# A change to a kernel

A Trainium2 kernel in Tile for eight cores. Each change is traced through the code before it is run; then its result is given, and at the end why.

## The inputs

From the reference program:

~~~python
kernel_name = 'mk_vit_tower_cls_d1_tok_img1024_r4_0a2d14'
~~~

The reference program's inputs, by name, type and shape, before any split over the cores:

~~~text
x: bfloat16 [64, 3, 96, 96]
cls_tok: bfloat16 [1, 1, 256]
L0_tok_W: bfloat16 [256, 768]
L0_tok_b: bfloat16 [256]
L0_attn_W_key: bfloat16 [256, 256]
L0_attn_W_query: bfloat16 [256, 256]
L0_attn_W_value: bfloat16 [256, 256]
L0_attn_W_proj: bfloat16 [256, 256]
L0_ffn_weight: bfloat16 [256, 256]
L0_ffn_bias: bfloat16 [256]
~~~

## The kernel

This version passes the check below.

~~~python
import contextlib
import ml_dtypes
import numpy as np
from concourse import bass_isa
import concourse.tile as tile
from concourse import mybir
from concourse import replica_groups as rg
F32 = mybir.dt.float32
BF16 = mybir.dt.bfloat16
OP = mybir.AluOpType
ACT = mybir.ActivationFunctionType
AX = mybir.AxisListType
REDMAX = bass_isa.ReduceOp.max
GROUPS = [list(range(8))]
T = 37
NT = 8 * T
H = NT // 2
SIZES = (72, 112, 112)
START = (0, 72, 184)
U = 112
def input_shard_spec():
    return {"x": (("core_a", "core_b", "hbm"), None, None, None)}
def _consts():
    import jax.numpy as jnp
    d = 128
    w = jnp.power(10000.0 * jnp.ones(d, dtype=jnp.float32), 2.0 * jnp.arange(d, dtype=jnp.float32) / d)
    pos = np.asarray(jnp.stack([jnp.sin(w), jnp.cos(w)], axis=1).reshape(-1), dtype=np.float32)
    pos = np.concatenate([pos - pos.mean(), pos.mean(keepdims=True)])
    hi = pos.astype(ml_dtypes.bfloat16)
    lo = (pos - hi.astype(np.float32)).astype(ml_dtypes.bfloat16)
    cls = (np.arange(NT) % T) == 0
    ind = np.stack([~cls / 256.0, cls / 256.0, ~cls * 1.0, ~cls * 1.0]).astype(ml_dtypes.bfloat16)
    return np.stack([hi, lo]), ind
def _peer(arm):
    me = arm.logical
    root = rg.logical_to_physical_core_id(me - me % 8, arm.node_id_4)
    peer = rg.CoreAddress.from_physical(root)
    mask = rg.get_dma_mask_from_physical(arm.pa.phys, root)
    return peer.pnc, peer.rid, mask
def kernel(tc: tile.TileContext, ins: dict, outs: list) -> None:
    nc = tc.nc
    cpos, cind = _consts()
    cdram = (nc.inline_tensor(cpos, name="kpos"), nc.inline_tensor(cind, name="kind"))
    with tc.sbuf_pool(name="sb", bufs=1) as sb, tc.psum_pool(name="ps", bufs=1) as pool:
        n = [0]
        def ps(shape, dt, name, bank):
            n[0] += 1
            return pool.tile(shape, dt, name=f"{name}_{n[0]}", tag=f"{name}_{n[0]}", offset=2048 * bank)
        every = sb.tile([128, 64], F32, name="every")
        G = sb.tile([U, 7, 3, 256], BF16, name="G")
        every2 = sb.tile([128, 64], F32, name="every2")
        G2 = sb.tile([U, 8, 768], BF16, name="G2")
        with tc.manual_schedule(), contextlib.ExitStack() as stack:
            def collective():
                return stack.enter_context(tc.collective(replica_groups=GROUPS, shared_outs=[every[:], G[:], every2[:], G2[:]], sems=9))
            _main(tc, nc, ins, outs[0], cdram, sb, ps, every, G, every2, G2, collective)
def _main(tc, nc, ins, out, cdram, sb, ps, every, G, every2, G2, collective):
    v, s, g, pe, sy = nc.vector, nc.scalar, nc.gpsimd, nc.tensor, nc.sync
    x = ins["x"]
    W = sb.tile([128, 2, 768], BF16, name="W")
    xs = sb.tile([96, 3, 768], BF16, name="xs")
    def load_x(eng, c):
        eng.dma_start(out=xs[:, c, :], in_=x[:, c, :, :].rearrange("n h w -> n (h w)").rearrange("n (k f) -> n k f", f=768))
    def wtile(name):
        return sb.tile([128, 2, 256], BF16, name="t_" + name)
    wn = {}
    def load_w(eng, name):
        t = sb.tile([128, 2, 256], BF16, name="n_" + name)
        eng.dma_start(out=t[:], in_=ins[name][:, :].rearrange("(h p) c -> p h c", p=128))
        wn[name] = t
    s.preload_act_table_set("natural_log_exp_and_others")
    sy.dma_start(out=W[:], in_=ins["L0_tok_W"][:, :].rearrange("(h p) d -> p h d", p=128))
    load_x(s, 0)
    load_x(sy, 1)
    load_x(s, 2)
    wkT, wqT, wvT = wtile("wk"), wtile("wq"), wtile("wv")
    def load_t(eng, t, name):
        eng.dma_start_transpose(out=t[:], in_=ins[name][:, :])
    load_w(sy, "L0_ffn_weight")
    load_t(sy, wkT, "L0_attn_W_key")
    load_w(sy, "L0_attn_W_proj")
    load_t(sy, wqT, "L0_attn_W_query")
    load_t(sy, wvT, "L0_attn_W_value")
    ind = sb.tile([4, NT], BF16, name="ind")
    crow = sb.tile([4, 257], BF16, name="crow")
    s.dma_start(out=crow[2:4], in_=cdram[0][:, :])
    s.dma_start(out=ind[:], in_=cdram[1][:, :])
    warm = sb.tile([128, 128], BF16, name="warm")
    v.memset(warm[:], 0.0)
    identf = sb.tile([128, 128], F32, name="identf")
    v.memset(identf[:], 0.0)
    rb = sb.tile([2, 256], BF16, name="rb")
    mb = sb.tile([2, 256], BF16, name="mb")
    v.memset(mb[:], 1.0)
    g.dma_start(out=rb[0:1], in_=ins["L0_tok_b"][:].rearrange("(o c) -> o c", o=1))
    g.dma_start(out=rb[1:2], in_=ins["cls_tok"][0, :, :])
    g.affine_select(out=identf[:], in_=identf[:], pattern=[[1, 128]], compare_op=OP.not_equal, fill=1.0, base=0, channel_multiplier=-1)
    g.dma_start(out=mb[1:2], in_=ins["L0_ffn_bias"][:].rearrange("(o c) -> o c", o=1))
    pwarm = ps([128, 512], F32, "pwarm", 7)
    many = warm[:].rearrange("p (o c) -> p o c", o=1).to_broadcast([128, 4, 128])
    for k in range(13):
        pe.matmul(pwarm[:, 0:256], warm[:], many[:, 0:2], start=True, stop=True)
    cmat = sb.tile([128, 2, 256], BF16, name="cmat")
    v.memset(cmat[:], -1.0 / 256.0)
    ones = sb.tile([128, 128], BF16, name="ones")
    v.memset(ones[:], 1.0 / 256.0)
    ident = sb.tile([128, 128], BF16, name="ident")
    v.tensor_copy(out=ident[:], in_=identf[:])
    for kt in range(2):
        v.tensor_scalar(out=cmat[:, kt, kt * 128 : kt * 128 + 128], in0=identf[:], scalar1=-1.0 / 256.0, scalar2=None, op0=OP.add)
    par = sb.tile([128, 2], F32, name="par")
    for r in range(2):
        v.tensor_reduce(out=par[:, r : r + 1], in_=identf[:].rearrange("p (h r d) -> p r h d", r=2, d=16)[:, r], axis=AX.XY, op=OP.add)
    epsc = sb.tile([128, 1], F32, name="epsc")
    sel = sb.tile([128, 2, 64], BF16, name="sel")
    mrow = sb.tile([128, 8, T], BF16, name="mrow")
    onesblk = sb.tile([128, 32], BF16, name="onesblk")
    vblk = sb.tile([128, 8, 8, 32], BF16, name="vblk")
    dT = sb.tile([128, 2, 300], BF16, name="dT")
    sq = sb.tile([128, 2, NT], BF16, name="sq")
    xn = [sb.tile([128, 2, H + 27], BF16, name=f"xn{i}") for i in range(2)]
    km = [sb.tile([128, 2, 4, 2, 64], BF16, name=f"km{i}") for i in range(2)]
    qT = [sb.tile([128, 2, H], BF16, name=f"qT{i}") for i in range(2)]
    OT = sb.tile([128, 300, 2], BF16, name="OT")
    mean = sb.tile([2, 300], BF16, name="mean")
    xq = sb.tile([128, 3, 2, U], BF16, name="xq")
    am = sb.tile([128, 8], F32, name="am")
    am0 = sb.tile([U, 3], F32, name="am0")
    ob = sb.tile([U, 3, 256], BF16, name="ob")
    span = sb.tile([128, 6], F32, name="span")
    wa0 = sb.tile([128, 1], F32, name="wa0")
    wa = sb.tile([128, 4], F32, name="wa")
    g.memset(epsc[:], 1e-5)
    g.memset(mrow[:], 0.0)
    g.affine_select(out=mrow[0:64], in_=mrow[0:64], pattern=[[0, 8], [1, T]], compare_op=OP.is_ge, fill=-1e30, base=0, channel_multiplier=-1)
    g.tensor_copy(out=mrow[64:128], in_=mrow[0:64])
    def pool_rest():
        g.memset(am[:], -448.0 * 2**20)
        g.memset(am0[:, 0:1], 1e-3)
        g.memset(span[:], 0.0)
        for r in range(2):
            g.tensor_copy(out=sel[0:64, r, :], in_=identf[0:64, 0:64])
            g.tensor_copy(out=sel[64:128, r, :], in_=identf[64:128, 64:128])
        g.partition_all_reduce(wa[:, 0:1], wa0[:], channels=128, reduce_op=REDMAX)
        for i in range(2):
            g.memset(xn[i][:, :, H:], 0.0)
            g.memset(km[i][:].rearrange("p h n r k -> p (h n r) k")[:, :, T:64], 0.0)
        g.memset(OT[:, NT:], 0.0)
        g.memset(vblk[:], 0.0)
        g.memset(onesblk[:], 0.0)
        g.memset(onesblk[0:64, 0:16], 2.0**-8)
        g.memset(onesblk[64:128, 16:32], 2.0**-8)
        g.memset(mean[:], 1.0)
        g.memset(ob[:], 0.0)
    xr = sb.tile([96, 3, 6, 128], BF16, name="xr")
    xT = sb.tile([128, 3, 6, 96], BF16, name="xT")
    wT = sb.tile([128, 6, 256], BF16, name="wT")
    Wv = W[:].rearrange("p h (a k c) -> p h c a k", a=2, c=3)
    def copy(eng, dst, src):
        eng.copy(out=dst, in_=src) if eng is s else eng.tensor_copy(out=dst, in_=src)
    def reorder(c):
        v.tensor_copy(
            out=xr[:, c].rearrange("p w (h q) -> p w h q", h=8),
            in_=xs[:, c, :].rearrange("p (h w q) -> p w h q", h=8, w=6),
        )
    def xprep(c, eng):
        px = ps([128, 6, 96], BF16, "px", 4 + c)
        for w in range(6):
            pe.transpose(out=px[:, w, :], in_=xr[:, c, w], identity=ident[0:96, 0:96])
        copy(eng, xT[:, c], px[:])
    wpm = sb.tile([128, 8], BF16, name="wpm")
    nm = sb.tile([128, 6], F32, name="nm")
    def wmeans():
        p = ps([128, 6], F32, "pcw", 0)
        for q in range(6):
            for kt in range(2):
                pe.matmul(p[:, q : q + 1], Wv[:, kt, q // 2, q % 2, :], ones[:, 0:1], start=(kt == 0), stop=(kt == 1))
        return p
    pws = {}
    def wprep(c):
        pw = ps([128, 2, 256], BF16, "pw", 1 + c)
        for a in range(2):
            for kt in range(2):
                pe.transpose(out=pw[:, a, kt * 128 : kt * 128 + 128], in_=Wv[:, kt, c, a, :], identity=ident[:])
        pws[c] = pw
    def wcopy(q, eng):
        if eng is s:
            s.activation(out=wT[:, q, :], in_=pws[q // 2][:, q % 2], func=ACT.Identity, bias=nm[:, q : q + 1])
        else:
            v.tensor_scalar(out=wT[:, q, :], in0=pws[q // 2][:, q % 2], scalar1=nm[:, q : q + 1], scalar2=None, op0=OP.add)
    def tpose(t, name, bank):
        p = ps([128, 2, 256], BF16, "p_" + name, bank)
        for kt in range(2):
            for hf in range(2):
                pe.transpose(out=p[:, kt, hf * 128 : hf * 128 + 128], in_=t[:, hf, kt * 128 : kt * 128 + 128], identity=ident[:])
        return p
    wpc = wtile("wpc")
    wn_f = wn["L0_ffn_weight"]
    msum = sb.tile([2, 1], F32, name="msum")
    def patch(c, dst, lhs, nh, first=False, parts=(0, 1)):
        for a in parts:
            q = 2 * c + a
            rhs = xT[:, c].rearrange("p w (nh a) -> p a nh w", a=2)[:, a, nh]
            for k, (d, l) in enumerate(zip(dst, lhs(q))):
                pe.matmul(d, l, rhs, start=(first and a == 0 and k == 0), stop=(q == 5), skip_group_check=True)
    def inner(p):
        return p.rearrange("p (n t) -> p n t", t=T)[:, :, 1:T]
    pcw = wmeans()
    reorder(0)
    wprep(0)
    v.tensor_scalar(out=nm[:], in0=pcw[:], scalar1=-1.0, scalar2=None, op0=OP.mult)
    v.tensor_copy(out=wpm[:, 2:8], in_=pcw[:])
    wcopy(0, s)
    wcopy(1, s)
    reorder(1)
    v.tensor_reduce(out=msum[:], in_=rb[:], axis=AX.X, op=OP.add)
    reorder(2)
    wprep(1)
    wcopy(2, s)
    wcopy(3, s)
    v.tensor_scalar(out=crow[0:2, 0:256], in0=rb[:], scalar1=256.0, scalar2=msum[:], op0=OP.mult, op1=OP.subtract)
    xprep(0, v)
    v.tensor_copy(out=crow[0:2, 256:257], in_=msum[:])
    xprep(1, v)
    wprep(2)
    wcopy(4, s)
    wcopy(5, s)
    xprep(2, v)
    v.tensor_reduce(out=wa0[:], in_=wn_f[:], axis=AX.XY, op=OP.max, apply_absolute_value=True)
    v.tensor_scalar(out=wa0[:], in0=wa0[:], scalar1=1.0, scalar2=None, op0=OP.max)
    pool_rest()
    cc = collective()
    wp = wn["L0_attn_W_proj"]
    cut = (slice(0, H), slice(H, NT))
    rs = sb.tile([128, NT], F32, name="rs")
    pd = [ps([128, 2, 256], F32, "pd", i) for i in range(2)]
    def patch_d(c, i, parts=(0, 1)):
        dst = [inner(pd[i][:, hf, 0:H]) for hf in range(2)]
        patch(c, dst, lambda q: [wT[:, q, hf * 128 : hf * 128 + 128] for hf in range(2)], slice(24 * i, 24 * i + 24), c == 0, parts)
    def rows(dst, lhs, c, first):
        pe.matmul(dst, lhs, ind[:, c], start=first, stop=False, skip_group_check=True)
    def rows_d(i):
        for hf in range(2):
            rows(pd[i][:, hf, 0:H], crow[:, hf * 128 : hf * 128 + 128], cut[i], False)
    pvar = {}
    def square1(i):
        if i == 0:
            s.activation(out=sq[:, :, cut[i]], in_=pd[i][:, :, 0:H], func=ACT.Square)
        else:
            v.tensor_tensor(out=sq[:, :, cut[i]], in0=dT[:, :, cut[i]], in1=dT[:, :, cut[i]], op=OP.mult)
    def variance(i, bank):
        pvar[i] = ps([128, 256], F32, "pvar", bank)
        for kt in range(2):
            pe.matmul(pvar[i][:, 0:H], ones[:], sq[:, kt, cut[i]], start=(kt == 0), stop=(kt == 1))
    def rstd(i):
        s.activation(out=rs[:, cut[i]], in_=pvar[i][:, 0:H], func=ACT.Ln, bias=epsc[:])
        s.activation(out=rs[:, cut[i]], in_=rs[:, cut[i]], func=ACT.Exp, scale=-0.5)
    def rowsave(i, eng):
        copy(eng, dT[:, :, cut[i]], pd[i][:, :, 0:H])
    def normal(i):
        c = cut[i]
        v.tensor_tensor(out=xn[i][:, :, 0:H], in0=dT[:, :, c], in1=rs[:, c].rearrange("p (o c) -> p o c", o=1).to_broadcast([128, 2, H]), op=OP.mult)
    def qk(w, i, name, bank):
        p = ps([128, 2, H], F32, name, bank)
        for hf in range(2):
            for kt in range(2):
                pe.matmul(p[:, hf, :], w[:, kt, hf * 128 : hf * 128 + 128], xn[i][:, kt, 0:H], start=(kt == 0), stop=(kt == 1))
        return p
    def kevac(p, i, r, eng):
        src = p[:].rearrange("p h (n t) -> p h n t", t=T)
        dst = km[i][:, :, :, r, 0:T]
        m = par[:, r : r + 1]
        if eng is s:
            s.activation(out=dst, in_=src, func=ACT.Copy, scale=m)
        else:
            v.tensor_scalar(out=dst, in0=src, scalar1=m, scalar2=None, op0=OP.mult)
    def qevac(p, i):
        v.tensor_copy(out=qT[i][:], in_=p[:])
    pv = {}
    def vmat(i, bank, n0, n1):
        if n0 == 0:
            pv[i] = ps([128, 4, 128], F32, "pv", bank)
        for n in range(n0, n1):
            for kt in range(2):
                for r in range(2):
                    pe.matmul(pv[i][64 * r : 64 * r + 64, n, :], xn[i][:, kt, n * T : n * T + 64], wvT[:, kt].rearrange("p (h r d) -> p r h d", r=2, d=16)[:, r], start=(kt == 0), stop=(kt == 1), skip_group_check=True)
    def vevac(i):
        for r in range(2):
            rows = slice(64 * r, 64 * r + 64)
            dst = vblk[rows, 4 * i : 4 * i + 4, :, 16 * r : 16 * r + 16].rearrange("p n h d -> p (n h) d")
            v.tensor_copy(out=dst, in_=pv[i][rows].rearrange("p n (h d) -> p (n h) d", d=16))
    E = [[sb.tile([128, 4, 2, 2, T], BF16, name=f"E{i}{b}") for b in range(2)] for i in range(2)]
    rec = sb.tile([128, 2, 4, 2, T], F32, name="rec")
    pS, pD, pO = {}, {}, {}
    def masks(i, b, bank):
        pS[i, b] = ps([128, 2, 512], F32, "pS", bank)
        for j in range(2):
            k = slice(64 * j, 64 * j + 64)
            pe.matmul(pS[i, b][:, j, 0:NT], sel[k].rearrange("p a k -> p (a k)"), mrow[k].rearrange("p a q -> p (a q)"), start=True, stop=False, skip_group_check=True)
    def scores(i):
        for n in range(4):
            for hf in range(2):
                for b in range(2):
                    for j in range(2):
                        r = slice(32 * (2 * b + j), 32 * (2 * b + j) + 32)
                        pe.matmul(
                            pS[i, b][:, j, (n * 2 + hf) * T : (n * 2 + hf) * T + T],
                            km[i][r, hf, n].rearrange("p r k -> p (r k)"), qT[i][r, hf, n * T : n * T + T],
                            start=False, stop=True, skip_group_check=True,
                        )
    def exps(i, b):
        s.activation(
            out=E[i][b][:].rearrange("p n j h q -> p j n (h q)"),
            in_=pS[i, b][:, :, 0:NT].rearrange("p j (n c) -> p j n c", n=4), func=ACT.Exp, scale=1.0 / 1024.0,
        )
    def denominators(i):
        for j in range(4):
            pe.matmul(pD[i][32 * j : 32 * j + 32, 0:NT], onesblk[:], E[i][j // 2][:, :, j % 2].rearrange("p n h q -> p n (h q)"), start=True, stop=True)
    def values(i):
        for n in range(4):
            for hf in range(2):
                for j in range(4):
                    pe.matmul(
                        pO[i][32 * j : 32 * j + 32, (n * 2 + hf) * T : (n * 2 + hf) * T + T],
                        vblk[:, 4 * i + n, 4 * hf + j, :], E[i][j // 2][:, n, j % 2, hf, :], start=True, stop=True,
                    )
    def rlog(i):
        s.activation(out=rec[:, i].rearrange("p n h q -> p (n h q)"), in_=pD[i][:, 0:NT], func=ACT.Ln)
    def rexp(i):
        r = rec[:, i].rearrange("p n h q -> p (n h q)")
        s.activation(out=r, in_=r, func=ACT.Exp, scale=-1.0)
    def least(i):
        v.tensor_reduce(out=span[:, 3 + i : 4 + i], in_=rec[:, i].rearrange("p n h q -> p (n h q)"), axis=AX.X, op=OP.max)
    def normalise(i, n0, n1):
        v.tensor_tensor(
            out=OT[:, i * H + n0 * T : i * H + n1 * T, :].rearrange("p (n q) h -> p n h q", q=T),
            in0=pO[i][:, 0:NT].rearrange("p (n h q) -> p n h q", n=4, h=2)[:, n0:n1], in1=rec[:, i, n0:n1], op=OP.mult,
        )
    R4, GRID = 1.0 + 2.0**-20, 1.5 * 2**14
    wn8 = sb.tile([128, 2, 256], BF16, name="wn8")
    wb = sb.tile([128, 2, 256], F32, name="wb")
    wr = sb.tile([128, 2, 256], F32, name="wr")
    tok = [slice(a, a + m) for a, m in zip(START, SIZES)]
    pd2 = [None] * 3
    def carry(u, bank):
        pd2[u] = ps([SIZES[u], 512], F32, "pd2", bank)
        for kt in range(2):
            pe.matmul(pd2[u][:, 0:256], dT[:, kt, tok[u]], cmat[:, kt, :], start=(kt == 0), stop=False)
    def project(u):
        for kt in range(2):
            pe.matmul(pd2[u][:, 0:256], OT[:, tok[u], kt], wpc[:, kt, :], start=False, stop=(kt == 1))
    def fill(k, bank, cols=512):
        p = ps([128, 512], F32, "pidle", bank)
        for _ in range(k):
            pe.matmul(p[:, 0 : cols // 128 * 128], warm[:], many[:, 0 : cols // 128], start=True, stop=True)
    pms = []
    def means_x(bank):
        pm = ps([1, 512], F32, "pm", bank)
        pms.append(pm)
        rows(pm[:, 0:NT], crow[:, 256:257], slice(0, NT), True)
        for c in range(3):
            patch(c, [inner(pm[:, 0:NT])], lambda q: [wpm[:, 2 + q : 3 + q]], slice(0, 48))
    def means_o():
        for kt in range(2):
            pe.matmul(pms[0][:, 0:NT], wpm[:, kt : kt + 1], OT[:, 0:NT, kt], start=False, stop=(kt == 1), skip_group_check=True)
    patch_d(0, 0)
    patch_d(0, 1)
    patch_d(1, 0)
    rows_d(0)
    patch_d(2, 0)
    rows_d(1)
    patch_d(1, 1)
    square1(0)
    rowsave(0, s)
    patch_d(2, 1, (0,))
    variance(0, 2)
    patch_d(2, 1, (1,))
    rowsave(1, v)
    square1(1)
    masks(0, 0, 6)
    pc = ps([128, 2, 256], F32, "pc", 0)
    for kt in range(2):
        for hf in range(2):
            pe.matmul(pc[:, kt, :], wp[:, hf, kt * 128 : kt * 128 + 128], cmat[:, hf, :], start=(hf == 0), stop=(hf == 1))
    variance(1, 3)
    pfb = ps([128, 4], F32, "pfb", 2)
    for kt in range(2):
        for hf in range(2):
            pe.matmul(pfb[:, kt : kt + 1], wp[:, hf, kt * 128 : kt * 128 + 128], ones[:, 0:1], start=(hf == 0), stop=(hf == 1))
    for i in range(2):
        rstd(i)
    normal(0)
    v.reciprocal(out=wa[:, 1:2], in_=wa[:, 0:1])
    v.tensor_scalar(out=am[:, 7:8], in0=wa[:, 0:1], scalar1=448.0**-2, scalar2=None, op0=OP.mult)
    def centred(kt):
        v.tensor_scalar(out=wpc[:, kt], in0=pc[:, kt], scalar1=2.0**-16, scalar2=None, op0=OP.mult)
    v.tensor_scalar(out=wpm[:, 0:2], in0=pfb[:, 0:2], scalar1=2.0**-16, scalar2=None, op0=OP.mult)
    v.tensor_scalar(out=wpc[:], in0=pc[:], scalar1=2.0**-16, scalar2=None, op0=OP.mult)
    normal(1)
    masks(0, 1, 4)
    pkA = qk(wkT, 0, "pk", 1)
    pqA = qk(wqT, 0, "pq", 3)
    kevac(pkA, 0, 0, s)
    kevac(pkA, 0, 1, s)
    qevac(pqA, 0)
    v.tensor_scalar(out=wb[:], in0=wn_f[:], scalar1=wa[:, 1:2], scalar2=448.0 * 2**20, op0=OP.mult, op1=OP.mult)
    vmat(0, 2, 0, 3)
    pkB = []
    for hf, bank in enumerate((0, 1)):
        pkB.append(ps([128, H], F32, "pk", bank))
        for kt in range(2):
            pe.matmul(pkB[hf][:], wkT[:, kt, hf * 128 : hf * 128 + 128], xn[1][:, kt, 0:H], start=(kt == 0), stop=(kt == 1))
    for r in range(2):
        s.activation(out=km[1][:, 0, :, r, 0:T], in_=pkB[0][:].rearrange("p (n t) -> p n t", t=T), func=ACT.Copy, scale=par[:, r : r + 1])
    v.tensor_tensor(
        out=km[1][:, 1, :, :, 0:T], in0=pkB[1][:].rearrange("p (n o t) -> p n o t", t=T, o=1).to_broadcast([128, 4, 2, T]),
        in1=par[:].rearrange("p (a r b) -> p a r b", a=1, b=1).to_broadcast([128, 4, 2, T]), op=OP.mult,
    )
    scores(0)
    pqB = ps([128, 2, H], F32, "pq", 3)
    for hf in range(2):
        for kt in range(2):
            pe.matmul(pqB[:, hf, :], wqT[:, kt, hf * 128 : hf * 128 + 128], xn[1][:, kt, 0:H], start=(kt == 0), stop=(kt == 1))
    vmat(0, 2, 3, 4)
    exps(0, 0)
    exps(0, 1)
    qevac(pqB, 1)
    masks(1, 0, 0)
    masks(1, 1, 6)
    scores(1)
    exps(1, 0)
    exps(1, 1)
    vevac(0)
    vmat(1, 3, 0, 4)
    pD[0] = ps([128, 512], F32, "pD", 5)
    denominators(0)
    vevac(1)
    pO[0] = ps([128, 512], F32, "pO", 1)
    values(0)
    pD[1] = ps([128, 512], F32, "pD", 0)
    denominators(1)
    rlog(0)
    rexp(0)
    rlog(1)
    rexp(1)
    carry(0, 4)
    carry(1, 2)
    pO[1] = ps([128, 512], F32, "pO", 7)
    values(1)
    normalise(0, 0, 4)
    project(0)
    carry(2, 6)
    least(0)
    normalise(1, 0, 1)
    normalise(1, 1, 4)
    least(1)
    project(1)
    project(2)
    means_x(3)
    def square(u):
        s.activation(out=junk[0 : SIZES[u], u], in_=pd2[u][:, 0:256], func=ACT.Square, accum_out=span[0 : SIZES[u], u : u + 1])
    def peak(u):
        v.tensor_reduce(out=am0[0 : SIZES[u], u : u + 1], in_=pd2[u][:, 0:256], axis=AX.X, op=OP.max, apply_absolute_value=True)
    junk = sb.tile([U, 3, 256], BF16, name="junk")
    for u in range(3):
        square(u)
        peak(u)
    v.tensor_reduce(out=span[:, 5:6], in_=span[:, 0:5], axis=AX.X, op=OP.add)
    r2 = sb.tile([U, 4, 3], F32, name="r2")
    def inverse(step):
        if step == 0:
            v.reciprocal(out=r2[:, 3], in_=am0[:])
            s.activation(out=r2[:, 0], in_=span[0:U, 0:3], func=ACT.Ln, scale=1.0 / 256.0, bias=epsc[0:U])
            s.activation(out=r2[:, 1], in_=r2[:, 0], func=ACT.Exp, scale=0.5)
            s.activation(out=r2[:, 2], in_=r2[:, 0], func=ACT.Exp, scale=-0.5)
        else:
            v.scalar_tensor_tensor(out=am[0:U, 0:3], in0=r2[:, 3], scalar=-448.0 * 2**20, in1=r2[:, 1], op0=OP.mult, op1=OP.mult)
            v.scalar_tensor_tensor(out=am[0:U, 4:7], in0=am0[:], scalar=am[0:U, 7:8], in1=r2[:, 2], op0=OP.mult, op1=OP.mult)
    inverse(0)
    v.tensor_scalar(out=am[:, 3:4], in0=span[:, 5:6], scalar1=1e26, scalar2=0.5, op0=OP.is_lt, op1=OP.is_lt)
    inverse(1)
    v.scalar_tensor_tensor(out=wr[:], in0=wb[:], scalar=R4, in1=wb[:], op0=OP.mult, op1=OP.subtract)
    v.tensor_scalar(out=wn8[:], in0=wr[:], scalar1=GRID, scalar2=GRID, op0=OP.add, op1=OP.subtract)
    mine = sb.tile([128, 8], F32, name="mine")
    g.partition_all_reduce(mine[:], am[:], channels=128, reduce_op=REDMAX)
    inc = cc.remote_dma_broadcast_einops(every[:], mine[:], remote_sem=cc.sems[0], repeat="R p f -> S p (R f)")
    cc.wait_inc(cc.sems[0], inc, acquire=[every[:]])
    xh = sb.tile([U, 3, 256], BF16, name="xh")
    pxh = [ps([128, 2, 512], BF16, "pxh", b) for b in (0, 1)]
    def restore(u):
        pe.matmul(pd2[u][:, 0:256], mean[:, tok[u]], mb[:], start=False, stop=True, skip_group_check=True)
    def hat(u):
        s.activation(out=xh[0 : SIZES[u], u], in_=pd2[u][:, 0:256], func=ACT.Copy, scale=r2[0 : SIZES[u], 2, u : u + 1])
    def flip(u):
        for hf in range(2):
            pe.transpose(out=pxh[u > 0][:, hf, max(u - 1, 0) * U : max(u - 1, 0) * U + SIZES[u]], in_=xh[0 : SIZES[u], u, hf * 128 : hf * 128 + 128], identity=ident[0 : SIZES[u], 0 : SIZES[u]])
    means_o()
    for u in range(3):
        hat(u)
        flip(u)
        if u < 2:
            fill(1, 7)
    pwf = [tpose(wn8, "wf", 5)]
    fill(1, 7)
    copy(s, mean[0:1, 0:NT], pms.pop()[:, 0:NT])
    for u in range(3):
        restore(u)
    fill(1, 7, 416)
    xa = sb.tile([128, 4], F32, name="xa")
    qb = sb.tile([128, 3, 2, U], F32, name="qb")
    qr = sb.tile([128, 3, 2, U], F32, name="qr")
    wqs = sb.tile([128, 2, 256], BF16, name="wqs")
    def scales(src):
        v.tensor_reduce(out=xa[:, 1:2], in_=src[:, :, 4:8], axis=AX.XY, op=OP.max)
        v.tensor_reduce(out=xa[:, 0:1], in_=src[:, :, 0:3], axis=AX.XY, op=OP.max)
    def blow(u, eng):
        src = pxh[u > 0][:, :, max(u - 1, 0) * U : max(u - 1, 0) * U + SIZES[u]]
        if eng is s:
            s.activation(out=qb[:, u, :, 0 : SIZES[u]], in_=src, func=ACT.Copy, scale=xa[:, 0:1])
        else:
            v.tensor_scalar(out=qb[:, u, :, 0 : SIZES[u]], in0=src, scalar1=xa[:, 0:1], scalar2=None, op0=OP.mult)
    def grid(u):
        v.scalar_tensor_tensor(out=qr[:, u, :, 0 : SIZES[u]], in0=qb[:, u, :, 0 : SIZES[u]], scalar=-R4, in1=qb[:, u, :, 0 : SIZES[u]], op0=OP.mult, op1=OP.add)
        v.tensor_scalar(out=xq[:, u, :, 0 : SIZES[u]], in0=qr[:, u, :, 0 : SIZES[u]], scalar1=GRID, scalar2=GRID, op0=OP.add, op1=OP.subtract)
    def ffn(u):
        for kt in range(2):
            pe.matmul(pd2[u][:, 0:256], xq[:, u, kt, 0 : SIZES[u]], wqs[:, kt, :], start=False, stop=(kt == 1), skip_group_check=True)
    def weigh():
        s.activation(out=wqs[:], in_=pwf[-1][:], func=ACT.Copy, scale=xa[:, 1:2])
    redo = sb.tile([128, 1], mybir.dt.int32, name="redo")
    every8 = every[:].rearrange("p (r f) -> p r f", f=8)
    scales(every8)
    blow(0, v)
    weigh()
    blow(1, s)
    blow(2, s)
    for u in range(3):
        grid(u)
        ffn(u)
    v.tensor_reduce(out=redo[:], in_=every8[:, :, 3], axis=AX.X, op=OP.max)
    copy(s, ob[0 : SIZES[0], 0], pd2[0][:, 0:256])
    copy(s, ob[0 : SIZES[1], 1], pd2[1][:, 0:256])
    copy(s, ob[0 : SIZES[2], 2], pd2[2][:, 0:256])
    of = out[:, :, :].rearrange("n t c -> (n t) c")
    og = of.rearrange("(r t) c -> r t c", t=NT)
    near, far = slice(0, 3), slice(3, 7)
    for arm in tc.SwitchCoreId(engines=[mybir.EngineType.Pool, mybir.EngineType.SP, mybir.EngineType.Activation]):
        r = arm.logical % 8
        if r == 0:
            def total(group):
                kps = [rg.logical_to_physical_core_id(arm.logical + k + 1, arm.node_id_4) for k in range(7)[group]]
                return sum(bin(rg.get_dma_mask_from_physical(kp, arm.pa.phys)).count("1") for kp in kps)
            def own(u, eng):
                eng.dma_start(out=of[tok[u], :], in_=ob[0 : SIZES[u], u])
            def others(u, group, eng):
                sem = cc.sems[1 + u if group is near else 6 + u]
                cc.wait_inc(sem, total(group), acquire=[G[0 : SIZES[u], group, u, :]])
                eng.dma_start(out=og[1:8, tok[u], :][group].rearrange("r p c -> p r c"), in_=G[0 : SIZES[u], group, u, :])
            for u in range(3):
                own(u, g)
            others(0, near, sy)
            others(0, far, sy)
            others(1, near, s)
            others(1, far, sy)
            others(2, near, s)
            others(2, far, sy)
        else:
            pnc, rid, mask = _peer(arm)
            for u in range(3):
                cc.remote_dma(G[0 : SIZES[u], r - 1, u], ob[0 : SIZES[u], u], remote_sem=cc.sems[1 + u if r < 4 else 6 + u], pid=pnc, routing_id=rid, dma_engine_mask=mask)
    flag = nc.values_load(redo[0:1, 0:1], skip_runtime_bounds_check_because="the flag is a maximum of zeros and ones")
    with tc.If(flag > 0):
        for n in range(8):
            i, m = n // 4, n % 4
            pz = ps([T, 4, 512], F32, "pz", 0)
            for hf in range(2):
                for j in range(4):
                    c = slice(128 * hf, 128 * hf + 128)
                    r = slice(32 * j, 32 * j + 32)
                    pe.matmul(pz[:, j, c], mrow[0:64, 0, :], sel[0:64].rearrange("p a k -> p (a k)"), start=True, stop=False, skip_group_check=True)
                    pe.matmul(pz[:, j, c], qT[i][r, hf, m * T : m * T + T], km[i][r, hf, m].rearrange("p r k -> p (r k)"), start=False, stop=True, skip_group_check=True)
            pz16 = pz[:, :, 0:256].rearrange("p j (g k) -> p j g k", k=64)
            mx = sb.tile([T, 4, 4], F32, name=f"mx{n}")
            sh = sb.tile([T, 4, 4, 64], F32, name=f"sh{n % 2}_{n}", tag=f"sh{n % 2}")
            eq = sb.tile([T, 8, 128], BF16, name=f"eq{n % 2}_{n}", tag=f"eq{n % 2}")
            v.tensor_reduce(out=mx[:], in_=pz16, axis=AX.X, op=OP.max)
            v.tensor_tensor(out=sh[:], in0=pz16, in1=mx[:].rearrange("p j (g o) -> p j g o", o=1).to_broadcast([T, 4, 4, 64]), op=OP.subtract)
            s.activation(out=eq[:].rearrange("p g k -> p (g k)"), in_=sh[:].rearrange("p j g k -> p (j g k)"), func=ACT.Exp, scale=1.0 / 1024.0)
            pt = ps([128, 8, T + 1], BF16, "pt", 4)
            for k in range(8):
                pe.transpose(out=pt[:, k, 0:T], in_=eq[:, k], identity=ident[0:T, 0:T])
            for b in range(2):
                v.tensor_copy(out=E[i][b][:, m], in_=pt[:].rearrange("p (b j h) q -> p b j h q", h=2, b=2)[:, b, :, :, 0:T])
        for i in range(2):
            pD[i] = ps([128, 512], F32, "pD", 3)
            denominators(i)
            rlog(i)
            rexp(i)
            least(i)
            pO[i] = ps([128, 512], F32, "pO", 4)
            values(i)
            normalise(i, 0, 4)
        for u in range(3):
            pd2[u] = ps([SIZES[u], 512], F32, "pd2", 5 + u)
            for kt in range(2):
                pe.matmul(pd2[u][:, 0:256], dT[:, kt, tok[u]], cmat[:, kt, :], start=(kt == 0), stop=False)
            project(u)
            square(u)
            peak(u)
        inverse(0)
        inverse(1)
        mine2 = sb.tile([128, 8], F32, name="mine2")
        g.partition_all_reduce(mine2[:], am[:], channels=128, reduce_op=REDMAX)
        inc = cc.remote_dma_broadcast_einops(every2[:], mine2[:], remote_sem=cc.sems[4], repeat="R p f -> S p (R f)")
        cc.wait_inc(cc.sems[4], inc, acquire=[every2[:]])
        means_x(4)
        means_o()
        copy(v, mean[0:1, 0:NT], pms.pop()[:, 0:NT])
        pxh[:] = [ps([128, 2, 512], BF16, "pxh", b) for b in (0, 1)]
        for u in range(3):
            hat(u)
            flip(u)
            restore(u)
        pwf.append(tpose(wn8, "wf", 2))
        scales(every2[:].rearrange("p (r f) -> p r f", f=8))
        weigh()
        for u in range(3):
            blow(u, v)
            grid(u)
            ffn(u)
            copy(v, ob[0 : SIZES[u], u], pd2[u][:, 0:256])
        inc = cc.remote_dma_broadcast_einops(G2[:], ob[:].rearrange("p u c -> p (u c)"), remote_sem=cc.sems[5], repeat="R p f -> S p R f")
        cc.wait_inc(cc.sems[5], inc, acquire=[G2[:]])
        for u in range(3):
            sy.dma_start(out=og[:, tok[u], :].rearrange("r p c -> p r c"), in_=G2[0 : SIZES[u], :, u * 256 : u * 256 + 256])
~~~

## The check

Each version is built for the chip and then run in the instruction-level simulator with its race detector on. The run must end, and the outputs must be finite and agree with the reference within bounds. A version can fail by a data race, a semaphore race, a deadlock, NaN or inf, wrong values, a read of memory that it has not written, or a refusal by the build. The simulator fills memory that was never written with NaN and refuses most reads of bytes that still belong to an earlier tile. Tile gives a tile its slot at its first write; tiles of one tag take their slots in the order in which the code first writes them, while other ready work may be reordered; a deadlock over slots is found when the kernel is built.

## Change 1, to the kernel above

~~~diff
--- before.py
+++ after.py
@@ -15,9 +15,9 @@
 T = 37
 NT = 8 * T
 H = NT // 2
-SIZES = (72, 112, 112)
-START = (0, 72, 184)
-U = 112
+SIZES = (64, 120, 112)
+START = (0, 64, 184)
+U = 120
 def input_shard_spec():
     return {"x": (("core_a", "core_b", "hbm"), None, None, None)}
 def _consts():
@@ -506,19 +506,20 @@
     for u in range(3):
         restore(u)
     fill(1, 7, 416)
-    xa = sb.tile([128, 4], F32, name="xa")
+    xa = sb.tile([128, 1], F32, name="xa")
+    xw = sb.tile([128, 1], F32, name="xw")
     qb = sb.tile([128, 3, 2, U], F32, name="qb")
     qr = sb.tile([128, 3, 2, U], F32, name="qr")
     wqs = sb.tile([128, 2, 256], BF16, name="wqs")
     def scales(src):
-        v.tensor_reduce(out=xa[:, 1:2], in_=src[:, :, 4:8], axis=AX.XY, op=OP.max)
-        v.tensor_reduce(out=xa[:, 0:1], in_=src[:, :, 0:3], axis=AX.XY, op=OP.max)
+        v.tensor_reduce(out=xa[:], in_=src[:, :, 0:3], axis=AX.XY, op=OP.max)
+        v.tensor_reduce(out=xw[:], in_=src[:, :, 4:8], axis=AX.XY, op=OP.max)
     def blow(u, eng):
         src = pxh[u > 0][:, :, max(u - 1, 0) * U : max(u - 1, 0) * U + SIZES[u]]
         if eng is s:
-            s.activation(out=qb[:, u, :, 0 : SIZES[u]], in_=src, func=ACT.Copy, scale=xa[:, 0:1])
+            s.activation(out=qb[:, u, :, 0 : SIZES[u]], in_=src, func=ACT.Copy, scale=xa[:])
         else:
-            v.tensor_scalar(out=qb[:, u, :, 0 : SIZES[u]], in0=src, scalar1=xa[:, 0:1], scalar2=None, op0=OP.mult)
+            v.tensor_scalar(out=qb[:, u, :, 0 : SIZES[u]], in0=src, scalar1=xa[:], scalar2=None, op0=OP.mult)
     def grid(u):
         v.scalar_tensor_tensor(out=qr[:, u, :, 0 : SIZES[u]], in0=qb[:, u, :, 0 : SIZES[u]], scalar=-R4, in1=qb[:, u, :, 0 : SIZES[u]], op0=OP.mult, op1=OP.add)
         v.tensor_scalar(out=xq[:, u, :, 0 : SIZES[u]], in0=qr[:, u, :, 0 : SIZES[u]], scalar1=GRID, scalar2=GRID, op0=OP.add, op1=OP.subtract)
@@ -526,13 +527,13 @@
         for kt in range(2):
             pe.matmul(pd2[u][:, 0:256], xq[:, u, kt, 0 : SIZES[u]], wqs[:, kt, :], start=False, stop=(kt == 1), skip_group_check=True)
     def weigh():
-        s.activation(out=wqs[:], in_=pwf[-1][:], func=ACT.Copy, scale=xa[:, 1:2])
+        s.activation(out=wqs[:], in_=pwf[-1][:], func=ACT.Copy, scale=xw[:])
     redo = sb.tile([128, 1], mybir.dt.int32, name="redo")
     every8 = every[:].rearrange("p (r f) -> p r f", f=8)
     scales(every8)
     blow(0, v)
+    blow(1, s)
     weigh()
-    blow(1, s)
     blow(2, s)
     for u in range(3):
         grid(u)
~~~

### Trace

1. The diff, hunk by hunk.
 - Constants: `SIZES` goes to (64, 120, 112), `START` to (0, 64, 184), `U` to 120. This touches every tile shaped by `U` (`G`, `xq`, `am0`, `ob`, `junk`, `r2`, `xh`, `qb`, `qr`), the PSUM tiles `pd2`, column offsets in `pxh`, the slices `tok`, and remote writes into `G`.
 - `xa` shrinks from [128, 4] to [128, 1] and a new tile `xw` [128, 1] appears.
 - `scales` writes `xa` first, then `xw`; `blow` takes `xa[:]`.
 - `weigh` takes `xw[:]`.
 - On the Activation queue, `blow(1, s)` moves ahead of `weigh()`.

2. Does the token cover still close? 0+64 = 64, 64+120 = 184, 184+112 = 296 = `NT`. `tok` is 0:64, 64:184, 184:296, with no gap and no overlap. `dT`, `mean` and `OT` have 300 columns, so the slices stay inside.

3. Does each `project` read finished `OT` columns? `project(0)` needs tokens 0:64, and `normalise(0, 0, 4)` writes 0:148 before it in the code. `project(1)` needs 64:184, and `project(2)` needs 184:296. Both stand after `normalise(1, 0, 1)` (148:185) and `normalise(1, 1, 4)` (185:296). Covered.

4. PSUM shapes. `pd2[u]` is [64, 512], [120, 512], [112, 512] F32, which is 2048 bytes per partition, one bank each, in banks 4, 2 and 6 as before. An output of 120 columns of the stationary operand fits 128. By the PSUM page of the Trainium skill, the clear by `start` covers whole quadrants: partitions 0:128 of that bank for u=1. No other group lives there at that time, since `pv` in bank 2 was evacuated by `vevac(0)` ahead of `carry(1, 2)`.

5. `pxh` packing. For u=0 the columns are 0:64 of the bank 0 tile. For u=1 they are 0:120 of the bank 1 tile, and for u=2 they are 120:232, since `max(u - 1, 0) * U` = 120. The row is 512 wide, so both fit and do not overlap. These are bf16 transposes with even counts 64, 120 and 112; the start at element 120 is byte 240, a multiple of 4, so every pair is an aligned word. `identity=ident[0:120, 0:120]` lies inside [128, 128].

6. The split of `xa`. `scales(every8)` writes `xa` from fields 0:3 and `xw` from fields 4:8, both on all 128 partitions. `blow` then reads `xa[:]` and `weigh` reads `xw[:]`; each name is written before its first read. A [128, 1] F32 pointer is a legal scale for ScalarE and a legal scalar for VectorE. The swap of `blow(1, s)` and `weigh()` changes no dependency: `wqs` is still written before `ffn(0)` in the code, and `qb[:, 1]` before `grid(1)`. In the `If` branch, `scales`, `weigh` and then `blow(u, v)` likewise find both tiles written.

7. Space. `qb` and `qr` grow by 3·2·8·4 = 192 bytes per partition each, and `xq` by 96; `U` is the partition dimension of the other tiles and adds no bytes per partition. The growth is small.

8. Now the tiles with `U` partitions that are read whole. `ob` has `g.memset(ob[:], 0.0)`, so the read of `ob[:]` in the rare branch is covered. `xh` and `junk` are read, if at all, only at `0 : SIZES[u]`. `span` has `g.memset(span[:], 0.0)` on all 128 partitions, so `span[0:U, 0:3]` reads zeros where `square(u)` did not write. `epsc[0:U]` is fully set.

9. `am0` is [U, 3] = [120, 3]. Who writes it? `g.memset(am0[:, 0:1], 1e-3)` sets column 0 only, partitions 0:120. `peak(u)` writes `am0[0 : SIZES[u], u : u + 1]`:
 - u=0: partitions 0:64 of column 0; the memset holds 64:120.
 - u=1: partitions 0:120 of column 1, complete.
 - u=2: partitions 0:112 of column 2. Partitions 112:120 have no writer.
 Under the old sizes, columns 1 and 2 had 112 = `U` rows each, so only column 0 needed its memset. With `U` at 120, column 2 is short by eight rows.

10. Is that gap read? `inverse(0)` has `v.reciprocal(out=r2[:, 3], in_=am0[:])`, which takes [120, 3] and so includes `am0[112:120, 2]`. Could an earlier line have filled those bytes? `am0` is allocated once, under its own name in a pool with `bufs=1`, and the only other mention is `in0=am0[:]` in `inverse(1)`, a read. No printed line writes them. The read is on the main path, before any core switch and before the flag test, so every core meets it.

11. Where does it lead? The unwritten bytes are NaN. `r2[112:120, 3, 2]` becomes NaN, then `inverse(1)` writes NaN to `am[112:120, 2]` and `am[112:120, 6]`. The memset of `am` to -448·2^20 does not protect them, because `am[0:U, 0:3]` and `am[0:U, 4:7]` are overwritten. `g.partition_all_reduce(mine[:], am[:], ...)` then takes them in, and `mine` is broadcast to the eight cores. Whether the maximum keeps or drops a NaN, the Trainium skill does not say; the unwritten read has already happened.

12. The remaining places. The remote writes go to `G[0 : SIZES[u], r - 1, u]`, and `others` acquires and reads the same slice. Semaphore indices stay 1+u and 6+u. The totals come from masks and not from sizes, so the waits keep their counts.

13. Weighing. The offsets, banks, scalar split and queue swap close. The fault is step 9: column 2 of `am0` on partitions 112:120 is read by the reciprocal with no writer, on every schedule. The NaN of step 11 is its consequence and comes later; a report by that symptom (E) is the alternative. The forecast is a failure by a read of memory never written.

Verdict before the run: it reads memory that it has not written, or goes out of bounds (chance of passing: 4 in 100).

### Result

The version read memory that it had not written, or went out of bounds.

~~~text
concourse.bass_interp.WorkerFailure: Worker process crashed during simulation: 1 (exit code 1), 2 (exit code 1), 3 (exit code 1), 4 (exit code 1), 5 (exit code 1), 6 (exit code 1), 7 (exit code 1), 8 (exit code 1)
Worker 1 raised RuntimeError: Attempt to read data for sbuf tensor am0_182 (id: 44) accessed memory that's partially uninitialized
(The other workers' errors are in this exception's `raised`, and on stderr.)
~~~

## Trying a fix

Steps 9 and 10 found it: `am0_182` is the tile `am0`, partly uninitialised because partitions 112:120 of column 2 have no writer when `v.reciprocal` reads it whole. The repair widens the memset to all three columns, which covers every short piece.

~~~diff
--- before.py
+++ after.py
@@ -137,5 +137,5 @@
     def pool_rest():
         g.memset(am[:], -448.0 * 2**20)
-        g.memset(am0[:, 0:1], 1e-3)
+        g.memset(am0[:], 1e-3)
         g.memset(span[:], 0.0)
         for r in range(2):
~~~

The memset stands ahead of every `peak(u)` in the code, so real rows overwrite it. Spare rows hold 1e-3 with a zero in `span`: about -3.2 times 448·2^20 in fields 0:3 and 0.32 in place of a peak ratio of at least 1 in fields 4:7, so neither wins a maximum. The other tiles of 120 partitions are preset or read by `SIZES[u]`. What remains is an unseen rule on 120-row remote writes, a small risk, since 72 rows passed before. Chance of passing: 90 in 100.

The patched version passed the check.

The run confirms that with all three columns of `am0` preset the changed version passes; it was not run on a chip. The patch cures the fault and gives up nothing of the change. The forecast's "The other tiles of 120 partitions are preset or read by `SIZES[u]`" misses `r2`, which is read over all 120 rows and is safe because whole-row instructions write it. The code shows no other place to mend.

## Why change 1 failed

The rule comes from the check: a version can fail by a read that covers bytes never written, and the read of `am0[:]` by `v.reciprocal` is such a read. In the passing kernel `SIZES[1]` and `SIZES[2]` both equal `U = 112`, so column 0 was the only short one, and its memset covered it.

A chip would read leftover bytes. The code carries them through `am[0:U, 0:3]` and `am[0:U, 4:7]` into the maximum sent to every core as the quantisation scales: a negative or large leftover can spoil them, a small positive one is harmless by the arithmetic. Not run.

The trace in hindsight. The forecast of the trace was right: steps 9 and 10 decided it, by counting the rows written in each column and finding the reader of the whole tile.

The list in step 1 of tiles shaped by `U` omits `G2`, which is [U, 8, 768]; the omission does not touch the fault. The growth of 192 and 96 bytes, the `pxh` columns 120:232 and the token slices also recount correctly.

The result settles that the read is refused before the NaN of step 11 can travel. How the Pool maximum treats a NaN stays open. The trace named no second fault, and the new sizes, the split of `xa` and the swap with `weigh()` all stay in the patched version.

To carry over. When uneven chunk sizes are changed, compare each chunk with the padded dimension, column by column, and find which columns a partial memset covers. Where a later instruction reads the whole tile, a memset of one column protects it only while that column is the sole short one.
